# Prologue of the DLRM tower kernel: four staging buffers for the resident tables, first id load split in two, ids held as fp32

A Trainium2 kernel in raw Bass, reviewed for correctness before it was run.

## The reference

~~~python
import numpy as np
import jax
import jax.numpy as jnp
def _softmax(x, axis=-1):
    return jax.nn.softmax(x, axis=axis)
def _gelu(x):
    return jax.nn.gelu(x, approximate=True)
def _silu(x):
    return jax.nn.silu(x)
def _sigmoid(x):
    return jax.nn.sigmoid(x)
def _layernorm(x, axis=-1, eps=1e-05):
    m = jnp.mean(x, axis=axis, keepdims=True)
    v = jnp.var(x, axis=axis, keepdims=True)
    return (x - m) / jnp.sqrt(v + eps)
def _scatter_add(tgt, idx, src, axis=0):
    return tgt.at[idx].add(src)
def _segment_sum(src, seg, n):
    return jax.ops.segment_sum(src, seg, n)
kernel_name = 'mk_dlrm_tower_d1_rec_r8_f5af3c'
def setup_inputs(seed: int=0):
    np.random.seed(seed)
    _w = jnp.asarray
    def _rec_inputs():
        import jax
        import jax.numpy as jnp
        _tk = jax.random.key(seed)
        dense_ctx = jax.random.normal(jax.random.fold_in(_tk, 190), (2048, 16), jnp.float32)
        ids = jnp.stack([jax.random.randint(jax.random.fold_in(_tk, 200 + f), (2048,), 0, v, jnp.int32) for f, v in enumerate([1000, 1250, 1000, 1000, 1250, 1250, 125000, 12500, 1250, 12500, 1250, 1250, 1250, 1250, 1250, 12500, 1000, 12500, 1000, 12500, 1000, 1250, 12500, 1000, 1000, 1000, 1000])], axis=1)
        tbl_0 = 0.05 * jax.random.normal(jax.random.fold_in(_tk, 500 + 0), (1000, 128), jnp.float32)
        tbl_1 = 0.05 * jax.random.normal(jax.random.fold_in(_tk, 500 + 1), (1250, 128), jnp.float32)
        tbl_2 = 0.05 * jax.random.normal(jax.random.fold_in(_tk, 500 + 2), (1000, 128), jnp.float32)
        tbl_3 = 0.05 * jax.random.normal(jax.random.fold_in(_tk, 500 + 3), (1000, 128), jnp.float32)
        tbl_4 = 0.05 * jax.random.normal(jax.random.fold_in(_tk, 500 + 4), (1250, 128), jnp.float32)
        tbl_5 = 0.05 * jax.random.normal(jax.random.fold_in(_tk, 500 + 5), (1250, 128), jnp.float32)
        tbl_6 = 0.05 * jax.random.normal(jax.random.fold_in(_tk, 500 + 6), (125000, 128), jnp.float32)
        tbl_7 = 0.05 * jax.random.normal(jax.random.fold_in(_tk, 500 + 7), (12500, 128), jnp.float32)
        tbl_8 = 0.05 * jax.random.normal(jax.random.fold_in(_tk, 500 + 8), (1250, 128), jnp.float32)
        tbl_9 = 0.05 * jax.random.normal(jax.random.fold_in(_tk, 500 + 9), (12500, 128), jnp.float32)
        tbl_10 = 0.05 * jax.random.normal(jax.random.fold_in(_tk, 500 + 10), (1250, 128), jnp.float32)
        tbl_11 = 0.05 * jax.random.normal(jax.random.fold_in(_tk, 500 + 11), (1250, 128), jnp.float32)
        tbl_12 = 0.05 * jax.random.normal(jax.random.fold_in(_tk, 500 + 12), (1250, 128), jnp.float32)
        tbl_13 = 0.05 * jax.random.normal(jax.random.fold_in(_tk, 500 + 13), (1250, 128), jnp.float32)
        tbl_14 = 0.05 * jax.random.normal(jax.random.fold_in(_tk, 500 + 14), (1250, 128), jnp.float32)
        tbl_15 = 0.05 * jax.random.normal(jax.random.fold_in(_tk, 500 + 15), (12500, 128), jnp.float32)
        tbl_16 = 0.05 * jax.random.normal(jax.random.fold_in(_tk, 500 + 16), (1000, 128), jnp.float32)
        tbl_17 = 0.05 * jax.random.normal(jax.random.fold_in(_tk, 500 + 17), (12500, 128), jnp.float32)
        tbl_18 = 0.05 * jax.random.normal(jax.random.fold_in(_tk, 500 + 18), (1000, 128), jnp.float32)
        tbl_19 = 0.05 * jax.random.normal(jax.random.fold_in(_tk, 500 + 19), (12500, 128), jnp.float32)
        tbl_20 = 0.05 * jax.random.normal(jax.random.fold_in(_tk, 500 + 20), (1000, 128), jnp.float32)
        tbl_21 = 0.05 * jax.random.normal(jax.random.fold_in(_tk, 500 + 21), (1250, 128), jnp.float32)
        tbl_22 = 0.05 * jax.random.normal(jax.random.fold_in(_tk, 500 + 22), (12500, 128), jnp.float32)
        tbl_23 = 0.05 * jax.random.normal(jax.random.fold_in(_tk, 500 + 23), (1000, 128), jnp.float32)
        tbl_24 = 0.05 * jax.random.normal(jax.random.fold_in(_tk, 500 + 24), (1000, 128), jnp.float32)
        tbl_25 = 0.05 * jax.random.normal(jax.random.fold_in(_tk, 500 + 25), (1000, 128), jnp.float32)
        tbl_26 = 0.05 * jax.random.normal(jax.random.fold_in(_tk, 500 + 26), (1000, 128), jnp.float32)
        _rk = jax.random.fold_in(_tk, 7)
        W_top1 = 0.0521996 * jax.random.normal(jax.random.fold_in(_tk, 801), (367, 512), jnp.float32)
        W_top2 = 0.0441942 * jax.random.normal(jax.random.fold_in(_tk, 802), (512, 256), jnp.float32)
        W_top3 = 0.0625 * jax.random.normal(jax.random.fold_in(_tk, 803), (256, 1), jnp.float32)
        b_top1 = jnp.zeros((512,), jnp.float32)
        b_top2 = jnp.zeros((256,), jnp.float32)
        return (dense_ctx, ids, tbl_0, tbl_1, tbl_2, tbl_3, tbl_4, tbl_5, tbl_6, tbl_7, tbl_8, tbl_9, tbl_10, tbl_11, tbl_12, tbl_13, tbl_14, tbl_15, tbl_16, tbl_17, tbl_18, tbl_19, tbl_20, tbl_21, tbl_22, tbl_23, tbl_24, tbl_25, tbl_26, W_top1, b_top1, W_top2, b_top2, W_top3)
    dense_ctx, ids, tbl_0, tbl_1, tbl_2, tbl_3, tbl_4, tbl_5, tbl_6, tbl_7, tbl_8, tbl_9, tbl_10, tbl_11, tbl_12, tbl_13, tbl_14, tbl_15, tbl_16, tbl_17, tbl_18, tbl_19, tbl_20, tbl_21, tbl_22, tbl_23, tbl_24, tbl_25, tbl_26, W_top1, b_top1, W_top2, b_top2, W_top3 = _rec_inputs()
    def _L0_rec_setup():
        import jax, jax.numpy as jnp
        import numpy as np
        def _tri_indices(num_feas):
            return np.array([i * num_feas + j for j in range(1, num_feas) for i in range(j)], dtype=np.int32)
        key = jax.random.key(seed)
        batch, num_feas, embed_dim = (2048, 27, 128)
        inputs = jax.random.normal(key, (batch, num_feas, embed_dim), dtype=jnp.float32)
        return {'inputs': inputs, 'num_feas': num_feas}
    _L0_rec_all = _L0_rec_setup()
    _L0_rec_in = {k: v for k, v in _L0_rec_all.items() if k in ()}
    del _L0_rec_all
    return {'dense_ctx': dense_ctx, 'ids': ids, 'tbl_0': tbl_0, 'tbl_1': tbl_1, 'tbl_2': tbl_2, 'tbl_3': tbl_3, 'tbl_4': tbl_4, 'tbl_5': tbl_5, 'tbl_6': tbl_6, 'tbl_7': tbl_7, 'tbl_8': tbl_8, 'tbl_9': tbl_9, 'tbl_10': tbl_10, 'tbl_11': tbl_11, 'tbl_12': tbl_12, 'tbl_13': tbl_13, 'tbl_14': tbl_14, 'tbl_15': tbl_15, 'tbl_16': tbl_16, 'tbl_17': tbl_17, 'tbl_18': tbl_18, 'tbl_19': tbl_19, 'tbl_20': tbl_20, 'tbl_21': tbl_21, 'tbl_22': tbl_22, 'tbl_23': tbl_23, 'tbl_24': tbl_24, 'tbl_25': tbl_25, 'tbl_26': tbl_26, 'W_top1': W_top1, 'b_top1': b_top1, 'W_top2': W_top2, 'b_top2': b_top2, 'W_top3': W_top3}
def reference(dense_ctx, ids, tbl_0, tbl_1, tbl_2, tbl_3, tbl_4, tbl_5, tbl_6, tbl_7, tbl_8, tbl_9, tbl_10, tbl_11, tbl_12, tbl_13, tbl_14, tbl_15, tbl_16, tbl_17, tbl_18, tbl_19, tbl_20, tbl_21, tbl_22, tbl_23, tbl_24, tbl_25, tbl_26, W_top1, b_top1, W_top2, b_top2, W_top3):
    import jax
    import jax.numpy as jnp
    def _L0_rec_ref(inputs, num_feas):
        import jax, jax.numpy as jnp
        import numpy as np
        def _tri_indices(num_feas):
            return np.array([i * num_feas + j for j in range(1, num_feas) for i in range(j)], dtype=np.int32)
        dot = jnp.einsum('bnd,bmd->bnm', inputs, inputs)
        idx = jnp.asarray(_tri_indices(num_feas))
        flat = dot.reshape(inputs.shape[0], num_feas * num_feas)
        return flat[:, idx]
    e = jnp.stack([tbl_0[ids[:, 0]], tbl_1[ids[:, 1]], tbl_2[ids[:, 2]], tbl_3[ids[:, 3]], tbl_4[ids[:, 4]], tbl_5[ids[:, 5]], tbl_6[ids[:, 6]], tbl_7[ids[:, 7]], tbl_8[ids[:, 8]], tbl_9[ids[:, 9]], tbl_10[ids[:, 10]], tbl_11[ids[:, 11]], tbl_12[ids[:, 12]], tbl_13[ids[:, 13]], tbl_14[ids[:, 14]], tbl_15[ids[:, 15]], tbl_16[ids[:, 16]], tbl_17[ids[:, 17]], tbl_18[ids[:, 18]], tbl_19[ids[:, 19]], tbl_20[ids[:, 20]], tbl_21[ids[:, 21]], tbl_22[ids[:, 22]], tbl_23[ids[:, 23]], tbl_24[ids[:, 24]], tbl_25[ids[:, 25]], tbl_26[ids[:, 26]]], axis=1)
    z = _L0_rec_ref(e, 27)
    z = z.reshape(z.shape[0], -1)
    h = jnp.concatenate([z, dense_ctx], axis=1)
    h = jnp.maximum(h @ W_top1 + b_top1, 0.0)
    h = jnp.maximum(h @ W_top2 + b_top2, 0.0)
    y = h @ W_top3
    return y
_drawn_inputs = setup_inputs
def setup_inputs(seed=0):
    import zlib
    import numpy as np
    out = dict(_drawn_inputs(seed))
    spreads = {'b_top1': (0.0, 0.1), 'b_top2': (0.0, 0.1)}
    factors = {}
    for name, (base, spread) in spreads.items():
        noise = np.random.default_rng([zlib.crc32(name.encode()), seed]).standard_normal(out[name].shape)
        drawn = base * np.exp(spread * noise) if base else spread * noise
        out[name] = jnp.asarray(drawn.astype(out[name].dtype))
    for name, factor in factors.items():
        out[name] = (out[name] * factor).astype(out[name].dtype)
    return out
~~~

## The kernel before

This version passed the check below.

~~~python
from contextlib import ExitStack
import numpy as np
import concourse.bass as bass
from concourse import mybir
F32 = mybir.dt.float32
F32R = mybir.dt.float32r
F16 = mybir.dt.float16
I32 = mybir.dt.int32
ALU = mybir.AluOpType
ACT = mybir.ActivationFunctionType
P = 128
B, NF, D, CTX = 2048, 27, 128, 16
H1, H2 = 512, 256
TILES = 2
PAIRS = B // (TILES * P)
W = TILES * P
SIZES = [1000, 1250, 1000, 1000, 1250, 1250, 125000, 12500, 1250, 12500, 1250, 1250, 1250, 1250,
         1250, 12500, 1000, 12500, 1000, 12500, 1000, 1250, 12500, 1000, 1000, 1000, 1000]
MM_ROWS, CH = 1000, 8
MP = MM_ROWS // CH
NM = 7
MM_TABLES = [f for f in range(NF) if SIZES[f] == MM_ROWS][:NM]
GATHERED = [f for f in range(NF) if f not in MM_TABLES]
NG = len(GATHERED)
SLOTS = GATHERED + MM_TABLES
PARTS = 2
OH = 4
LOOK = 4
LK = [range(-(-NM * k // LOOK), -(-NM * (k + 1) // LOOK)) for k in range(LOOK)]
JOB_OF = {f: k for k in range(LOOK) for f in LK[k]}
TR = [range(a, min(a + 4, NG)) for a in range(0, NG, 4)]
NT = len(TR)
EMB_BANK = [k % 2 for k in range(LOOK)] + TILES * list(range(NT))
EMB_BY_DVE = [k % 2 for k in range(LOOK)] + [k % 2 for k in range(NT)] + [k in (0, 1, 3) for k in range(NT)]
EMB_JOBS = len(EMB_BANK)
DVE_JOBS = sum(EMB_BY_DVE)
ACT_JOBS = EMB_JOBS - DVE_JOBS
Q, G = 4, 32
GS = 8
STEPS = G // GS
SHIFTS, RUN = NF // 2, 9
PAIRS_CH = SHIFTS * RUN
KCH = NF // RUN
CTX_CH = [P - PAIRS_CH, CTX - (P - PAIRS_CH), 0]
K1 = [PAIRS_CH + n for n in CTX_CH]
JEXT = NF + SHIFTS
SLOT = 32
MLP_JOBS = 6
BANKS = 2
N1, N2 = H1 // P, H2 // P
def first_layer_rows():
    rows = np.zeros((P, KCH), np.int32)
    for c in range(KCH):
        for s in range(1, SHIFTS + 1):
            for r in range(RUN):
                i = c * RUN + r
                a, b = sorted((SLOTS[i], SLOTS[(i + s) % NF]))
                rows[(s - 1) * RUN + r, c] = b * (b - 1) // 2 + a
        for k in range(CTX_CH[c]):
            rows[PAIRS_CH + k, c] = NF * (NF - 1) // 2 + sum(CTX_CH[:c]) + k
    return rows
def dlrm_tower(nc, ids, ids_mm, w1_rows, ident_in, dense_ctx, tables, W1, b1, W2, b2, W3, out):
    with ExitStack() as ctx:
        def sb(name, shape, dt):
            return ctx.enter_context(nc.sbuf_tensor(name, shape, dt))
        def ps(name, shape):
            return ctx.enter_context(nc.psum_tensor(name, shape, F32))
        def sem(name):
            return ctx.enter_context(nc.semaphore(name))
        ident = sb("ident", [P, P], F32)
        row_of = sb("row_of", [P, CH], F32)
        row_of_i = sb("row_of_i", [P, CH], I32)
        w1_idx = sb("w1_idx", [P, KCH], I32)
        w1_sb = sb("w1_sb", [P, KCH, H1], F32)
        w2_sb = sb("w2_sb", [P, N1, H2], F32)
        w3_sb = sb("w3_sb", [P, N2], F32)
        b1_sb = sb("b1_sb", [P, N1], F32)
        b2_sb = sb("b2_sb", [P, N2], F32)
        parts = sb("parts", [P, NM, PARTS, CH * D], F32R)
        idx = sb("idx", [P, TILES, NF], I32)
        rows = sb("rows", [P, TILES, NG, D], F32)
        ids_b = sb("ids_b", [P, NM, W], I32)
        ids_h = sb("ids_h", [P, NM, W], F16)
        onehot = sb("onehot", [P, OH, CH, W], F32R)
        embT = sb("embT", [P, TILES, P, SLOT], F32)
        blocks = sb("blocks", [P, TILES, NF, G], F32)
        turned = sb("turned", [P, TILES, JEXT * 32], F32)
        stage = turned[:, :, 0:CH * D]
        z = sb("z", [P, TILES, KCH, P], F32)
        zT = sb("zT", [P, KCH, W], F32)
        h1 = sb("h1", [P, N1, W], F32)
        h2 = sb("h2", [P, N2, W], F32)
        y = sb("y", [1, B], F32)
        emb_ps = [ps(f"emb_ps{k}", [P, 512]) for k in range(2)]
        gram_ps = [ps(f"gram_ps{k}", [P, 2, 512]) for k in range(2)]
        mlp_ps = [ps(f"mlp_ps{k}", [P, 512]) for k in range(2)]
        s_const = sem("s_const")
        s_w1idx = sem("s_w1idx")
        s_w1 = sem("s_w1")
        s_stage = [sem(f"s_stage{k}") for k in range(2)]
        s_high = sem("s_high")
        s_low = sem("s_low")
        s_rowi = sem("s_rowi")
        s_row = sem("s_row")
        s_pad = sem("s_pad")
        s_idx = [sem(f"s_idx{t}") for t in range(TILES)]
        s_idsb = sem("s_idsb")
        s_ctx = sem("s_ctx")
        s_rows = [[sem(f"s_rows{t}_{k}") for k in range(NT)] for t in range(TILES)]
        pool_waited = sem("pool_waited")
        s_ids = sem("s_ids")
        s_onehot = sem("s_onehot")
        emb_filled = sem("emb_filled")
        emb_act = sem("emb_act")
        emb_dve = sem("emb_dve")
        gram_filled = sem("gram_filled")
        gram_dve = sem("gram_dve")
        gram_act = sem("gram_act")
        s_turned = sem("s_turned")
        s_ext = sem("s_ext")
        s_z = sem("s_z")
        mlp_filled = sem("mlp_filled")
        mlp_moved = sem("mlp_moved")
        s_out = sem("s_out")
        def past(eng, s, value):
            if not (isinstance(value, int) and value <= 0):
                eng.wait_ge(s, value)
        def sweep(eng, body):
            body(0, True, False)
            with eng.Fori(1, PAIRS - 1) as p:
                body(p, False, False)
            body(PAIRS - 1, False, True)
        def sb_view(tile, first, dims, start=0, count=P):
            full = tile[:]
            pitch = full.ap[0][0]
            return bass.AP(full.tensor, start * pitch + first, [[pitch, count], *dims])
        def emb_bank(job):
            bank = EMB_BANK[job]
            return emb_ps[bank][:] if bank < 2 else gram_ps[bank // 2 - 1][:, bank % 2, :]
        def wait_moved(eng, p, job):
            if EMB_BY_DVE[job]:
                eng.wait_ge(emb_dve, p * DVE_JOBS + sum(EMB_BY_DVE[:job + 1]))
            else:
                eng.wait_ge(emb_act, p * ACT_JOBS + job + 1 - sum(EMB_BY_DVE[:job + 1]))
        def lookup_views(k):
            n = len(LK[k])
            return (sb_view(embT, NG + LK[k][0], [[1, n], [SLOT, W]]),
                    emb_ps[k % 2][:, 0:n * W].rearrange("d (f b) -> d f b", f=n))
        def row_views(t, k):
            n = len(TR[k])
            return (sb_view(embT, t * P * SLOT + TR[k][0], [[1, n], [SLOT, P]]),
                    emb_bank(LOOK + t * NT + k)[:, 0:n * P].rearrange("d (f b) -> d f b", f=n))
        def block_views(t, s, q):
            src = gram_ps[s % 2][q * 32:(q + 1) * 32, :, 0:4 * Q * NF].rearrange("i h (g c) -> i h g c", g=4)
            return (sb_view(blocks, t * NF * G + GS * s, [[4, 2], [1, 4], [G, NF]], q * 32, 32),
                    src[:, :, :, q * NF:(q + 1) * NF])
        block = ctx.enter_context(nc.Block())
        @block.sync
        def _(sp):
            def load_ids(p):
                src = ids_mm[:, bass.ts(p, W)]
                sp.dma_start(ids_b[:], src.partition_broadcast(P)).then_inc(s_idsb, 16)
            def load_idx(p, t):
                sp.dma_start(idx[:, t, :], ids[bass.ts(p * TILES + t, P), :]).then_inc(s_idx[t], 16)
            def load_table(k):
                src = tables[MM_TABLES[k]].rearrange("(p c) d -> p (c d)", c=CH)
                sp.dma_start(stage[0:MP, k % 2, :], src).then_inc(s_stage[k % 2], 16)
            def store_y(p):
                sp.dma_start(out[bass.ts(p, W), :].rearrange("n o -> o n"), y[:, bass.ts(p, W)]).then_inc(s_out, 16)
            load_idx(0, 0)
            load_idx(0, 1)
            load_ids(0)
            load_table(0)
            load_table(1)
            sp.dma_start(ident[:], ident_in).then_inc(s_const, 16)
            sp.dma_start(w1_idx[:], w1_rows).then_inc(s_w1idx, 16)
            sp.dma_start(w2_sb[:], W2.rearrange("(k p) n -> p k n", p=P)).then_inc(s_const, 16)
            with nc.allow_non_contiguous_dma(reason="short vectors, once"):
                sp.dma_start(w3_sb[:], W3.rearrange("(k p) n -> p (k n)", p=P)).then_inc(s_const, 16)
                sp.dma_start(b1_sb[:], b1.rearrange("(k p) -> p k", p=P)).then_inc(s_const, 16)
                sp.dma_start(b2_sb[:], b2.rearrange("(k p) -> p k", p=P)).then_inc(s_const, 16)
            for k in range(2, NM):
                sp.wait_ge(s_high, k - 1)
                sp.wait_ge(s_low, k - 1)
                load_table(k)
            def body(p, first, last):
                if not last:
                    sp.wait_ge(s_ids, p + 1)
                    load_ids(p + 1)
                if first:
                    sp.wait_ge(s_pad, 2)
                past(sp, mlp_filled, (p - 1) * MLP_JOBS + TILES)
                src = dense_ctx[bass.ts(p, W), :].rearrange("(t p) c -> p t c", p=P)
                for c in range(KCH):
                    if CTX_CH[c]:
                        at = sum(CTX_CH[:c])
                        sp.dma_start(z[:, :, c, PAIRS_CH:PAIRS_CH + CTX_CH[c]], src[:, :, at:at + CTX_CH[c]]
                                     ).then_inc(s_ctx, 16)
                if not last:
                    for t in range(TILES):
                        sp.wait_ge(emb_filled, p * EMB_JOBS + LOOK + (t + 1) * NT)
                        load_idx(p + 1, t)
                if not first:
                    sp.wait_ge(mlp_moved, BANKS + p * MLP_JOBS)
                    store_y(p - 1)
            sweep(sp, body)
            sp.wait_ge(mlp_moved, BANKS + PAIRS * MLP_JOBS)
            store_y(PAIRS - 1)
            sp.wait_ge(s_out, PAIRS * 16)
        @block.gpsimd
        def _(pool):
            pool.iota(row_of_i[:], [[1, CH]], base=0, channel_multiplier=CH).then_inc(s_rowi, 1)
            def load_w1():
                pool.wait_ge(s_w1idx, 16)
                for c in range(KCH):
                    n = K1[c]
                    pool.indirect_dma_start(w1_sb[0:n, c, :], None, W1,
                                            bass.IndirectOffsetOnAxis(w1_idx[0:n, c:c + 1], 0)
                                            ).then_inc(s_w1, 16)
            def body(p, first, last):
                for t in range(TILES):
                    pool.wait_ge(s_idx[t], (p + 1) * 16)
                    for k in range(NT):
                        past(pool, emb_filled, (p - 1) * EMB_JOBS + LOOK + t * NT + k + 1)
                        pool.sem_inc(pool_waited, 1)
                        for n in TR[k]:
                            f = GATHERED[n]
                            pool.indirect_dma_start(rows[:, t, n, :], None, tables[f],
                                                    bass.IndirectOffsetOnAxis(idx[:, t, f:f + 1], 0)
                                                    ).then_inc(s_rows[t][k], 16)
                if first:
                    load_w1()
            sweep(pool, body)
        @block.scalar
        def _(act):
            def split_high(k):
                act.wait_ge(s_stage[k % 2], 16 * (k // 2 + 1))
                nc.scalar.activation(parts[0:MP, k, 0, :], stage[0:MP, k % 2, :], ACT.Copy).then_inc(s_high, 1)
            def move_lookup(p, k):
                act.wait_ge(emb_filled, p * EMB_JOBS + k + 1)
                nc.scalar.activation(*lookup_views(k), ACT.Copy).then_inc(emb_act, 1)
            def move_rows(p, t, k):
                act.wait_ge(emb_filled, p * EMB_JOBS + LOOK + t * NT + k + 1)
                nc.scalar.activation(*row_views(t, k), ACT.Copy).then_inc(emb_act, 1)
            def move_z(p, t):
                act.wait_ge(mlp_filled, p * MLP_JOBS + t + 1)
                nc.scalar.activation(zT[:, :, t * P:(t + 1) * P],
                                     mlp_ps[t][:, 0:KCH * P].rearrange("k (c b) -> k c b", c=KCH),
                                     ACT.Copy).then_inc(mlp_moved, 1)
            def bias_relu(dst, bias, p, job, ns):
                act.wait_ge(mlp_filled, p * MLP_JOBS + job + 1)
                for m, n in enumerate(ns):
                    last = nc.scalar.activation(dst[:, n, :], mlp_ps[job % 2][:, m * W:(m + 1) * W], ACT.Relu,
                                                bias=bias[:, n:n + 1])
                last.then_inc(mlp_moved, 1)
            def move_y(p):
                act.wait_ge(mlp_filled, (p + 1) * MLP_JOBS)
                nc.scalar.activation(y[:, bass.ts(p, W)], mlp_ps[1][0:1, 0:W], ACT.Copy).then_inc(mlp_moved, 1)
            def keep_blocks(p, t, s):
                step = t * STEPS + s
                act.wait_ge(gram_filled, p * TILES * STEPS + step + 1)
                past(act, s_turned, (p - 1) * TILES + t + 1)
                for q in range(Q):
                    last = nc.scalar.activation(*block_views(t, s, q), ACT.Copy)
                last.then_inc(gram_act, 1)
            def layers(p, step):
                if step == 0:
                    move_z(p, 1)
                elif step == 1:
                    act.wait_ge(s_const, 16 * 5)
                    bias_relu(h1, b1_sb, p, 2, (0, 1))
                    bias_relu(h1, b1_sb, p, 3, (2, 3))
                elif step == 2:
                    bias_relu(h2, b2_sb, p, 4, (0, 1))
                else:
                    move_y(p)
            act.sem_inc(mlp_moved, BANKS)
            for k in range(NM):
                split_high(k)
            def body(p, first, last):
                for k in range(LOOK):
                    if not EMB_BY_DVE[k]:
                        move_lookup(p, k)
                    if not first and k < 3:
                        layers(p - 1, k)
                for t in range(TILES):
                    for k in range(NT):
                        if not EMB_BY_DVE[LOOK + t * NT + k]:
                            move_rows(p, t, k)
                    if t == 0 and not first:
                        layers(p - 1, 3)
                    for s in range(1, STEPS, 2):
                        keep_blocks(p, t, s)
                move_z(p, 0)
            sweep(act, body)
            for k in range(4):
                layers(PAIRS - 1, k)
        @block.vector
        def _(dve):
            def split_low(k):
                dve.wait_ge(s_stage[k % 2], 16 * (k // 2 + 1))
                dve.wait_ge(s_high, k + 1)
                nc.vector.tensor_tensor(parts[0:MP, k, 1, :], stage[0:MP, k % 2, :],
                                        parts[0:MP, k, 0, :].bitcast(F32), ALU.subtract).then_inc(s_low, 1)
            def convert_ids(p):
                dve.wait_ge(s_idsb, (p + 1) * 16)
                past(dve, s_onehot, p * NM)
                nc.vector.tensor_copy(ids_h[:], ids_b[:]).then_inc(s_ids, 1)
                dve.wait_ge(s_ids, p + 1)
            def make_onehot(p, k):
                before = [f for f in range(NM) if f % OH == k % OH and f < k]
                if before:
                    dve.wait_ge(emb_filled, p * EMB_JOBS + JOB_OF[before[-1]] + 1)
                else:
                    last_user = max(f for f in range(NM) if f % OH == k % OH)
                    past(dve, emb_filled, (p - 1) * EMB_JOBS + JOB_OF[last_user] + 1)
                for c in range(CH):
                    last = nc.vector.tensor_scalar(onehot[:, k % OH, c, :], ids_h[:, k, :], row_of[:, c:c + 1], None,
                                                   ALU.is_equal)
                last.then_inc(s_onehot, 1)
            def move_lookup(p, k):
                dve.wait_ge(emb_filled, p * EMB_JOBS + k + 1)
                nc.vector.tensor_copy(*lookup_views(k)).then_inc(emb_dve, 1)
            def move_rows(p, t, k):
                dve.wait_ge(emb_filled, p * EMB_JOBS + LOOK + t * NT + k + 1)
                nc.vector.tensor_copy(*row_views(t, k)).then_inc(emb_dve, 1)
            def keep_blocks(p, t, s):
                step = t * STEPS + s
                dve.wait_ge(gram_filled, p * TILES * STEPS + step + 1)
                for q in range(Q):
                    last = nc.vector.tensor_copy(*block_views(t, s, q))
                last.then_inc(gram_dve, 1)
            def turn(p, t):
                dve.wait_ge(gram_dve, (p * TILES + t + 1) * (STEPS // 2))
                dve.wait_ge(gram_act, (p * TILES + t + 1) * (STEPS // 2))
                past(dve, s_z, (p - 1) * TILES + t + 1)
                nc.vector.transpose(turned[:, t, 0:NF * G], blocks[:, t, :, :].rearrange("p j g -> p (j g)")
                                    ).then_inc(s_turned, 1)
                dve.wait_ge(s_turned, p * TILES + t + 1)
                nc.vector.tensor_copy(turned[:, t, NF * 32:], turned[:, t, 0:SHIFTS * 32]).then_inc(s_ext, 1)
                dve.wait_ge(s_ext, p * TILES + t + 1)
                past(dve, mlp_filled, (p - 1) * MLP_JOBS + t + 1)
                src = sb_view(turned, t * JEXT * 32 + 32, [[33 * RUN, KCH], [32, SHIFTS], [33, RUN]])
                dst = z[:, t, :, 0:PAIRS_CH].rearrange("b c (s r) -> b c s r", r=RUN)
                nc.vector.tensor_copy(dst, src).then_inc(s_z, 1)
            dve.memset(embT[:, :, :, NF:], 0.0).then_inc(s_pad, 1)
            dve.memset(z[:, :, 1:, PAIRS_CH:], 0.0).then_inc(s_pad, 1)
            dve.wait_ge(s_rowi, 1)
            nc.vector.tensor_copy(row_of[:], row_of_i[:]).then_inc(s_row, 1)
            convert_ids(0)
            dve.wait_ge(s_row, 1)
            for k in range(NM):
                split_low(k)
                if k < OH:
                    make_onehot(0, k)
            dve.wait_ge(s_low, NM)
            def body(p, first, last):
                for k in range(LOOK):
                    if EMB_BY_DVE[k]:
                        move_lookup(p, k)
                    for f in range(OH, NM):
                        if JOB_OF[f - OH] == k:
                            make_onehot(p, f)
                    if k == 1 and not last:
                        convert_ids(p + 1)
                    if k == 2 and not last:
                        make_onehot(p + 1, 0)
                        make_onehot(p + 1, 1)
                for t in range(TILES):
                    for k in range(NT):
                        if EMB_BY_DVE[LOOK + t * NT + k]:
                            move_rows(p, t, k)
                    if t:
                        turn(p, 0)
                    for s in range(0, STEPS, 2):
                        keep_blocks(p, t, s)
                        if t == 0 and not last:
                            make_onehot(p + 1, OH // 2 + s // 2)
                turn(p, 1)
            sweep(dve, body)
        @block.tensor
        def _(pe):
            def bank_free(p, job):
                bank = EMB_BANK[job]
                if bank >= 2:
                    t = (job - LOOK) // NT
                    past(pe, (gram_dve, gram_act)[bank // 2 - 1], (p * TILES + t) * (STEPS // 2))
                    return
                before = [j for j in range(EMB_JOBS) if EMB_BANK[j] == bank]
                at = before.index(job)
                if at:
                    wait_moved(pe, p, before[at - 1])
                elif not (isinstance(p, int) and p == 0):
                    wait_moved(pe, p - 1, before[-1])
            def lookup(p, k):
                bank_free(p, k)
                for m, f in enumerate(LK[k]):
                    pe.wait_ge(s_onehot, p * NM + f + 1)
                    if isinstance(p, int) and p == 0:
                        pe.wait_ge(s_low, f + 1)
                    for c in range(CH):
                        for part in range(PARTS):
                            last = nc.tensor.matmul(emb_ps[k % 2][:, m * W:(m + 1) * W],
                                                    parts[0:MP, f, part, c * D:(c + 1) * D],
                                                    onehot[0:MP, f % OH, c, :],
                                                    start=(c == 0 and part == 0),
                                                    stop=(c == CH - 1 and part == PARTS - 1))
                last.then_inc(emb_filled, 1)
            def transpose_rows(p, t, k):
                job = LOOK + t * NT + k
                bank_free(p, job)
                pe.wait_ge(s_rows[t][k], (p + 1) * 16 * len(TR[k]))
                for m, n in enumerate(TR[k]):
                    last = nc.tensor.transpose(emb_bank(job)[:, m * P:(m + 1) * P], rows[:, t, n, :], ident[:])
                last.then_inc(emb_filled, 1)
            def gram(p, t, s):
                step = t * STEPS + s
                past(pe, (gram_dve, gram_act)[s % 2], p * (TILES * STEPS // 2) + step // 2)
                for g in range(GS):
                    four = embT[:, t, (GS * s + g) * Q:(GS * s + g + 1) * Q, :]
                    last = nc.tensor.matmul(gram_ps[s % 2][:, g // 4, (g % 4) * Q * NF:(g % 4 + 1) * Q * NF],
                                            four.rearrange("d q f -> d (q f)"), four[:, :, 0:NF],
                                            start=True, stop=True)
                last.then_inc(gram_filled, 1)
            def transpose_z(p, t):
                pe.wait_ge(s_z, p * TILES + t + 1)
                pe.wait_ge(s_ctx, (p + 1) * 16 * sum(n > 0 for n in CTX_CH))
                pe.wait_ge(mlp_moved, p * MLP_JOBS + t + 1)
                for c in range(KCH):
                    last = nc.tensor.transpose(mlp_ps[t][:, c * P:(c + 1) * P], z[:, t, c, :], ident[:])
                last.then_inc(mlp_filled, 1)
            def layers(p, step):
                base = p * MLP_JOBS
                if step == 0:
                    transpose_z(p, 1)
                elif step == 1:
                    pe.wait_ge(s_w1, 16 * KCH)
                    pe.wait_ge(s_const, 16 * 5)
                    for job in (2, 3):
                        pe.wait_ge(mlp_moved, BANKS + base + 2)
                        for m in range(2):
                            n = 2 * (job - 2) + m
                            for c in range(KCH):
                                last = nc.tensor.matmul(mlp_ps[job % 2][:, m * W:(m + 1) * W],
                                                        w1_sb[0:K1[c], c, n * P:(n + 1) * P], zT[0:K1[c], c, :],
                                                        start=(c == 0), stop=(c == KCH - 1))
                        last.then_inc(mlp_filled, 1)
                elif step == 2:
                    pe.wait_ge(mlp_moved, BANKS + base + 4)
                    for m in range(N2):
                        for n in range(N1):
                            last = nc.tensor.matmul(mlp_ps[0][:, m * W:(m + 1) * W],
                                                    w2_sb[:, n, m * P:(m + 1) * P], h1[:, n, :],
                                                    start=(n == 0), stop=(n == N1 - 1))
                    last.then_inc(mlp_filled, 1)
                else:
                    pe.wait_ge(mlp_moved, BANKS + base + 5)
                    for m in range(N2):
                        last = nc.tensor.matmul(mlp_ps[1][0:1, 0:W], w3_sb[:, m:m + 1], h2[:, m, :],
                                                start=(m == 0), stop=(m == N2 - 1))
                    last.then_inc(mlp_filled, 1)
            pe.wait_ge(s_const, 16 * 5)
            pe.wait_ge(s_pad, 1)
            def body(p, first, last):
                for k in range(LOOK):
                    lookup(p, k)
                    if not first and k < 3:
                        layers(p - 1, k)
                for t in range(TILES):
                    for k in range(NT):
                        transpose_rows(p, t, k)
                    if t == 0 and not first:
                        layers(p - 1, 3)
                    jobs = range(LOOK + (t + 1) * NT)
                    wait_moved(pe, p, max(j for j in jobs if EMB_BY_DVE[j]))
                    wait_moved(pe, p, max(j for j in jobs if not EMB_BY_DVE[j]))
                    for s in range(STEPS):
                        gram(p, t, s)
                transpose_z(p, 0)
            sweep(pe, body)
            for k in range(4):
                layers(PAIRS - 1, k)
def kernel(**inputs):
    import concourse.bacc as bacc
    from concourse.bass_utils import run_bass_kernel_spmd
    nc = bacc.Bacc("TRN2", target_bir_lowering=False, num_devices=1)
    arrays = {}
    def give(name, a):
        a = np.ascontiguousarray(a)
        arrays[name] = a
        return nc.dram_tensor(name, a.shape, mybir.dt.from_np(a.dtype), kind="ExternalInput").ap()
    ids_in = np.asarray(inputs["ids"]).reshape(B // P, Q, G, NF).transpose(0, 2, 1, 3).reshape(B, NF)
    ids = give("in_ids", ids_in)
    ids_mm = give("in_ids_mm", ids_in[:, MM_TABLES].T)
    w1_rows = give("in_w1_rows", first_layer_rows())
    ident = give("in_ident", np.eye(P, dtype=np.float32))
    dense_ctx = give("in_dense_ctx", inputs["dense_ctx"])
    tables = [give(f"in_tbl_{f}", inputs[f"tbl_{f}"]) for f in range(NF)]
    W1, b1, W2, b2, W3 = (give(f"in_{n}", inputs[n]) for n in ("W_top1", "b_top1", "W_top2", "b_top2", "W_top3"))
    out = nc.dram_tensor("out", (B, 1), F32, kind="ExternalOutput").ap()
    dlrm_tower(nc, ids, ids_mm, w1_rows, ident, dense_ctx, tables, W1, b1, W2, b2, W3, out)
    r = run_bass_kernel_spmd(nc, [arrays], core_ids=[0])
    return r.results[0]["out"]
~~~

## The change

The change shortens the start-up before the first lookup matmul. Four resident tables can be in flight at once: two stage in `turned` and two in the room behind `y`, which is idle until the first result. The first pair's ids arrive in two loads, so one-hots 0 and 1 can be built while the tables are still landing. Ids are converted to fp32 instead of fp16, so input and output of the one-hot compare have the same width.

~~~diff
--- before.py
+++ after.py
@@ -3,9 +3,8 @@
 import concourse.bass as bass
 from concourse import mybir
 F32 = mybir.dt.float32
 F32R = mybir.dt.float32r
-F16 = mybir.dt.float16
 I32 = mybir.dt.int32
 ALU = mybir.AluOpType
 ACT = mybir.ActivationFunctionType
 P = 128
@@ -23,8 +22,9 @@
 GATHERED = [f for f in range(NF) if f not in MM_TABLES]
 NG = len(GATHERED)
 SLOTS = GATHERED + MM_TABLES
 PARTS = 2
+STAGES = 4
 OH = 4
 LOOK = 4
 LK = [range(-(-NM * k // LOOK), -(-NM * (k + 1) // LOOK)) for k in range(LOOK)]
 JOB_OF = {f: k for k in range(LOOK) for f in LK[k]}
@@ -79,33 +79,37 @@
         parts = sb("parts", [P, NM, PARTS, CH * D], F32R)
         idx = sb("idx", [P, TILES, NF], I32)
         rows = sb("rows", [P, TILES, NG, D], F32)
         ids_b = sb("ids_b", [P, NM, W], I32)
-        ids_h = sb("ids_h", [P, NM, W], F16)
+        ids_f = sb("ids_f", [P, NM, W], F32)
         onehot = sb("onehot", [P, OH, CH, W], F32R)
         embT = sb("embT", [P, TILES, P, SLOT], F32)
         blocks = sb("blocks", [P, TILES, NF, G], F32)
         turned = sb("turned", [P, TILES, JEXT * 32], F32)
-        stage = turned[:, :, 0:CH * D]
         z = sb("z", [P, TILES, KCH, P], F32)
         zT = sb("zT", [P, KCH, W], F32)
         h1 = sb("h1", [P, N1, W], F32)
         h2 = sb("h2", [P, N2, W], F32)
-        y = sb("y", [1, B], F32)
+        y_room = sb("y_room", [P, B], F32)
+        y = y_room[0:1, :]
+        stage = [turned[:, t, 0:CH * D] for t in range(TILES)] + [
+            y_room[:, k * CH * D:(k + 1) * CH * D] for k in range(STAGES - TILES)]
         emb_ps = [ps(f"emb_ps{k}", [P, 512]) for k in range(2)]
         gram_ps = [ps(f"gram_ps{k}", [P, 2, 512]) for k in range(2)]
         mlp_ps = [ps(f"mlp_ps{k}", [P, 512]) for k in range(2)]
         s_const = sem("s_const")
         s_w1idx = sem("s_w1idx")
         s_w1 = sem("s_w1")
-        s_stage = [sem(f"s_stage{k}") for k in range(2)]
+        s_stage = [sem(f"s_stage{k}") for k in range(STAGES)]
         s_high = sem("s_high")
         s_low = sem("s_low")
         s_rowi = sem("s_rowi")
         s_row = sem("s_row")
         s_pad = sem("s_pad")
         s_idx = [sem(f"s_idx{t}") for t in range(TILES)]
         s_idsb = sem("s_idsb")
+        s_ids_a = sem("s_ids_a")
+        s_conv_a = sem("s_conv_a")
         s_ctx = sem("s_ctx")
         s_rows = [[sem(f"s_rows{t}_{k}") for k in range(NT)] for t in range(TILES)]
         pool_waited = sem("pool_waited")
         s_ids = sem("s_ids")
@@ -159,30 +163,35 @@
         def _(sp):
             def load_ids(p):
                 src = ids_mm[:, bass.ts(p, W)]
                 sp.dma_start(ids_b[:], src.partition_broadcast(P)).then_inc(s_idsb, 16)
+            def load_first_ids(a, b, landed):
+                sp.dma_start(ids_b[:, a:b, :], ids_mm[a:b, 0:W].partition_broadcast(P)).then_inc(landed, 16)
             def load_idx(p, t):
                 sp.dma_start(idx[:, t, :], ids[bass.ts(p * TILES + t, P), :]).then_inc(s_idx[t], 16)
             def load_table(k):
                 src = tables[MM_TABLES[k]].rearrange("(p c) d -> p (c d)", c=CH)
-                sp.dma_start(stage[0:MP, k % 2, :], src).then_inc(s_stage[k % 2], 16)
+                sp.dma_start(stage[k % STAGES][0:MP, :], src).then_inc(s_stage[k % STAGES], 16)
             def store_y(p):
                 sp.dma_start(out[bass.ts(p, W), :].rearrange("n o -> o n"), y[:, bass.ts(p, W)]).then_inc(s_out, 16)
             load_idx(0, 0)
             load_idx(0, 1)
-            load_ids(0)
+            load_first_ids(0, 2, s_ids_a)
             load_table(0)
             load_table(1)
+            load_first_ids(2, NM, s_idsb)
+            load_table(2)
+            load_table(3)
             sp.dma_start(ident[:], ident_in).then_inc(s_const, 16)
             sp.dma_start(w1_idx[:], w1_rows).then_inc(s_w1idx, 16)
             sp.dma_start(w2_sb[:], W2.rearrange("(k p) n -> p k n", p=P)).then_inc(s_const, 16)
             with nc.allow_non_contiguous_dma(reason="short vectors, once"):
                 sp.dma_start(w3_sb[:], W3.rearrange("(k p) n -> p (k n)", p=P)).then_inc(s_const, 16)
                 sp.dma_start(b1_sb[:], b1.rearrange("(k p) -> p k", p=P)).then_inc(s_const, 16)
                 sp.dma_start(b2_sb[:], b2.rearrange("(k p) -> p k", p=P)).then_inc(s_const, 16)
-            for k in range(2, NM):
-                sp.wait_ge(s_high, k - 1)
-                sp.wait_ge(s_low, k - 1)
+            for k in range(STAGES, NM):
+                sp.wait_ge(s_high, k - STAGES + 1)
+                sp.wait_ge(s_low, k - STAGES + 1)
                 load_table(k)
             def body(p, first, last):
                 if not last:
                     sp.wait_ge(s_ids, p + 1)
@@ -233,10 +242,10 @@
             sweep(pool, body)
         @block.scalar
         def _(act):
             def split_high(k):
-                act.wait_ge(s_stage[k % 2], 16 * (k // 2 + 1))
-                nc.scalar.activation(parts[0:MP, k, 0, :], stage[0:MP, k % 2, :], ACT.Copy).then_inc(s_high, 1)
+                act.wait_ge(s_stage[k % STAGES], 16 * (k // STAGES + 1))
+                nc.scalar.activation(parts[0:MP, k, 0, :], stage[k % STAGES][0:MP, :], ACT.Copy).then_inc(s_high, 1)
             def move_lookup(p, k):
                 act.wait_ge(emb_filled, p * EMB_JOBS + k + 1)
                 nc.scalar.activation(*lookup_views(k), ACT.Copy).then_inc(emb_act, 1)
             def move_rows(p, t, k):
@@ -297,16 +306,16 @@
                 layers(PAIRS - 1, k)
         @block.vector
         def _(dve):
             def split_low(k):
-                dve.wait_ge(s_stage[k % 2], 16 * (k // 2 + 1))
+                dve.wait_ge(s_stage[k % STAGES], 16 * (k // STAGES + 1))
                 dve.wait_ge(s_high, k + 1)
-                nc.vector.tensor_tensor(parts[0:MP, k, 1, :], stage[0:MP, k % 2, :],
+                nc.vector.tensor_tensor(parts[0:MP, k, 1, :], stage[k % STAGES][0:MP, :],
                                         parts[0:MP, k, 0, :].bitcast(F32), ALU.subtract).then_inc(s_low, 1)
             def convert_ids(p):
                 dve.wait_ge(s_idsb, (p + 1) * 16)
                 past(dve, s_onehot, p * NM)
-                nc.vector.tensor_copy(ids_h[:], ids_b[:]).then_inc(s_ids, 1)
+                nc.vector.tensor_copy(ids_f[:], ids_b[:]).then_inc(s_ids, 1)
                 dve.wait_ge(s_ids, p + 1)
             def make_onehot(p, k):
                 before = [f for f in range(NM) if f % OH == k % OH and f < k]
                 if before:
@@ -314,9 +323,9 @@
                 else:
                     last_user = max(f for f in range(NM) if f % OH == k % OH)
                     past(dve, emb_filled, (p - 1) * EMB_JOBS + JOB_OF[last_user] + 1)
                 for c in range(CH):
-                    last = nc.vector.tensor_scalar(onehot[:, k % OH, c, :], ids_h[:, k, :], row_of[:, c:c + 1], None,
+                    last = nc.vector.tensor_scalar(onehot[:, k % OH, c, :], ids_f[:, k, :], row_of[:, c:c + 1], None,
                                                    ALU.is_equal)
                 last.then_inc(s_onehot, 1)
             def move_lookup(p, k):
                 dve.wait_ge(emb_filled, p * EMB_JOBS + k + 1)
@@ -346,14 +355,24 @@
             dve.memset(embT[:, :, :, NF:], 0.0).then_inc(s_pad, 1)
             dve.memset(z[:, :, 1:, PAIRS_CH:], 0.0).then_inc(s_pad, 1)
             dve.wait_ge(s_rowi, 1)
             nc.vector.tensor_copy(row_of[:], row_of_i[:]).then_inc(s_row, 1)
-            convert_ids(0)
+            dve.wait_ge(s_ids_a, 16)
+            nc.vector.tensor_copy(ids_f[:, 0:2, :], ids_b[:, 0:2, :]).then_inc(s_conv_a, 1)
             dve.wait_ge(s_row, 1)
-            for k in range(NM):
+            dve.wait_ge(s_conv_a, 1)
+            make_onehot(0, 0)
+            make_onehot(0, 1)
+            split_low(0)
+            split_low(1)
+            dve.wait_ge(s_idsb, 16)
+            nc.vector.tensor_copy(ids_f[:, 2:, :], ids_b[:, 2:, :]).then_inc(s_ids, 1)
+            dve.wait_ge(s_ids, 1)
+            for k in range(2, OH):
+                make_onehot(0, k)
                 split_low(k)
-                if k < OH:
-                    make_onehot(0, k)
+            for k in range(OH, NM):
+                split_low(k)
             dve.wait_ge(s_low, NM)
             def body(p, first, last):
                 for k in range(LOOK):
                     if EMB_BY_DVE[k]:
~~~

## The check

The check is the build for the chip, then a run in the instruction-level simulator with its race detector on. The run must end, and the outputs must be finite and agree with the reference within bounds. The ways it can end:

A. it passes
B. a data race: two accesses to the same memory (SBUF, PSUM or DRAM) that nothing orders, a PSUM bank conflict among them
C. a semaphore race: a wait that different increments can meet, or an increment or clear that is not ordered with a wait and can change what the wait sees
D. deadlock or hang: instructions wait on each other for ever, whether the build finds the cycle, the simulator stops, or the run times out
E. NaN or inf turns up in an output or on the way
F. wrong values: finite, but they differ from the reference by more than the check allows
G. a read of memory that was never written or still holds another tile's data, or an access out of bounds
H. the build refuses the kernel: no space, an operand or instruction that the hardware rules do not allow, or a check of the builder such as low-precision accumulation
I. the chip stops the program with an error

## The review, before the run

**Staging buffers.** `stage` now has four views: `turned[:, t, 0:1024]` for t = 0, 1 and `y_room` columns 0:1024 and 1024:2048. `turned` has 1280 columns per t and `y_room` has 2048, so all four fit.
- Tables 0 to 3 load with no wait. Tables 4, 5 and 6 reuse slots 0, 1 and 2.
- `sp.wait_ge(s_high, k - STAGES + 1)` and the matching `s_low` wait give 1, 2, 3. Those are the completions of both splits of tables 0, 1 and 2, so each reuse is ordered after its readers.
- `16 * (k // STAGES + 1)` is 16 for k = 0..3 and 32 for k = 4..6. Each slot semaphore has only one load in flight, because the second load waits on splits that already consumed the first.

**`y_room` against `y`.** This overlap is new and deserves the least trust. Tables 2 and 6 cover partition 0, columns 0:1024. `move_y(0)` writes partition 0, columns 0:256.
- ScalarE reaches `move_y(0)` after `act.wait_ge(mlp_filled, (p + 1) * MLP_JOBS)`.
- TensorE produces that count only after the pair-0 lookups, which waited `s_low` up to 7.
- `split_low(6)` itself waited `s_high` 7 and `s_stage[2]` 32. Every staging DMA, ScalarE read and VectorE read is therefore ordered before the first write of `y`.
- Later columns, over table 3, are written later still. `store_y` reads only what `move_y` wrote.

**`turned` against the transposes.** `turn(0, 0)` is on VectorE after `dve.wait_ge(s_low, NM)`, and `split_low` had waited for all of `s_high`. Safe.

**First ids.** `load_first_ids(0, 2, s_ids_a)` and `load_first_ids(2, NM, s_idsb)` write disjoint parts of `ids_b`. Together they cover all seven tables on 128 partitions.
- The first copy is fenced by `s_conv_a` before one-hots 0 and 1. The second is fenced by `s_ids` before one-hots 2 and 3.
- SP overwrites all of `ids_b` in `load_ids(1)` after `s_ids >= 1`. VectorE had already waited on `s_conv_a` before issuing the copy that raises `s_ids`, so both reads are covered.
- `s_idsb` is 16 after the prologue and 32 after `load_ids(1)`. `convert_ids(1)` waits 32 and then for `s_onehot` 7, so `ids_f` is not overwritten under a one-hot. `s_ids` remains one increment per pair.

**One-hot counts.** The prologue raises `s_onehot` in the order 0, 1, 2, 3. The body adds 4, 5 at k = 0 and 6 at k = 1. TensorE's `p * NM + f + 1` keeps its meaning. `row_of` is still fenced by `s_row`.

**Deadlock.** VectorE blocks on `split_low(0)`, which needs table 0 and `split_high(0)`; neither depends on VectorE. The second id load has no wait before it. Table 4 needs `s_low >= 1`, which is raised before any wait for table 4. `s_const` still receives five increments.

**Space.** Per partition the tensors sum to about 206,400 bytes. The largest are `parts` 57,344, `onehot` and `embT` 32,768 each, `rows` 20,480 and `turned` 10,240. The Trainium skill's SBUF page leaves about 208 KiB (212,992 bytes) usable. The old `[1, B]` tensor already reserved 8,192 bytes on every partition, so only the wider `ids_f` adds space, 3,584 bytes.

**Views and rules.** `y = y_room[0:1, :]` is an access pattern sliced with `bass.ts(p, W)`. The DRAM access patterns are sliced the same way, and the old `stage` view was already an SBUF access pattern sliced again. Both tensor inputs of `split_low` start at partition 0.

**Numerics.** Ids below 1000 and rows `8p + c` are exact in fp32, so the compare gives the same 0 and 1 as before. The high/low table split is unchanged. PSUM use, accumulation flags and the steady loop are also unchanged.

Chances: A 93, B 2, C 1, D 1, E 0.5, F 0.5, G 0.5, H 1, I 0.5.

Forecast: A.

## The result

The version passed the check.

## Why

The evidence is one pass of the new version and one pass of the version before it. No run with a part left out is shown, so the slips below are worked out from the code and not run.

**Slot counts.** Seven tables go through four slots, so tables 4, 5 and 6 return to slots 0, 1 and 2. Both readers wait for `16 * (k // STAGES + 1)`: 16 for tables 0 to 3, and 32 for tables 4 to 6. The reload waits for `s_high` and `s_low` at `k - STAGES + 1`, which is 1, 2 and 3, so both readers of the old table have finished.

Had the readers kept `k // 2 + 1`, table 2 would need 32 on its semaphore. The second 16 comes from `load_table(6)`, which stands behind `sp.wait_ge(s_high, k - STAGES + 1)` with value 3. In code order ScalarE stops in `split_high(2)` with `s_high` at 2, and SP stops before the load of table 6. ScalarE then waits for SP and SP for ScalarE.

**Staging behind `y`.** `y` is partition 0 of `y_room`, and tables 2, 3 and 6 land on 125 partitions of the same tensor. The first write of `y` is `move_y(0)`, which waits for six increments of `mlp_filled`. TensorE gives these only after the pair-0 lookups, where `pe.wait_ge(s_low, f + 1)` climbs to 7. VectorE raises the seventh only after `dve.wait_ge(s_high, k + 1)`, so every staging load and both reads of it are finished.

A clear of `y` placed beside the prologue's memsets would have no order against the load of table 2, and would be a race.

**Space.** The listed SBUF tensors sum to 206,404 bytes per partition. Two separate staging tensors of 4,096 bytes each would make 214,596, above the roughly 212,992 that the review took as usable. The room behind `y` was already reserved on all partitions.

**The split id load.** The two halves have their own semaphores, `s_ids_a` and `s_idsb`. The Trainium skill's page "DMA: Bandwidth & Descriptors" says that two transfers in flight on one semaphore can fill a count before either has wholly landed. A shared semaphore with a wait for 16 would have that fault. It would also shift the later count, since `convert_ids(1)` expects 32.

Of the two prologue conversions, only the second raises `s_ids`. VectorE waits for `s_conv_a` before it issues that conversion, so `sp.wait_ge(s_ids, p + 1)` lets SP overwrite `ids_b` only after both halves were read. Had the first conversion raised `s_ids` instead, that wait alone would no longer cover ids 2 to 6. The order would then rest on SP's earlier wait for `s_low` at 3 before `load_table(6)`, since VectorE issues `split_low(2)` after the second conversion and the wait on it.

**One-hot order and values.** The prologue raises `s_onehot` for 0, 1, 2 and 3, and the body adds 4, 5 and 6 before `convert_ids(p + 1)` waits for `(p + 1) * NM`. Ids below 1000 are exact in fp32.

The pass does not show whether the start became shorter, nor the margin of the numeric agreement.

## On a chip

The pass says nothing about the time gained. By the rule on the Trainium skill's page "DMA: Bandwidth & Descriptors", a load over 125 partitions issued from SP runs on five DMA engines, the lowest-numbered ones. Four such loads in flight would share those five, so the gain on a chip is open and not run.

## The review in hindsight

The forecast was right. The step that decided it was following `y_room` from the staging loads to `move_y(0)`. The review walked from `mlp_filled` back to the pair-0 lookups, to `s_low` at 7, to `s_high` at 7 and to the second load of slot 2. The overlap was new, and no single wait names both users, so a chain of waits has to close it.

Summing the tensors also mattered, because the pool of SBUF was nearly full.

One gap is real though harmless. The deadlock paragraph works out only table 4. Tables 5 and 6 need the same step: their loads wait for 2 and 3 on `s_high` and `s_low`. VectorE runs `split_low(1)` and `split_low(2)` before `split_low(4)`, the first that needs a reloaded slot, and ScalarE runs its splits in order. `split_low(2)` stands behind `dve.wait_ge(s_idsb, 16)`, whose load SP issues before any wait, as the review noted.

## What to carry to other kernels

When the number of staging slots changes, recompute the slot index, the readers' wait values and the reload's wait values together, and work out each reused slot with numbers. When a buffer is borrowed from a tensor used later, follow the semaphores from the owner's first write back to the borrower's last read. When one load is split into two that are in flight together and one part is waited for before the other, give each part its own semaphore, and let the release of the source buffer depend on the reads of both parts.
